# A change to a kernel

A Trainium2 kernel in raw Bass. Each change is traced through the code before it is run; then its result is given, and at the end why.

## The inputs

From the reference program:

~~~python
kernel_name = 'mk_gnn_resnorm_d4_gnn_r16_a645b5'
~~~

The reference program's inputs, by name, type and shape:

~~~text
x: float32 [3125, 64]
src: int32 [100000]
dst: int32 [100000]
edge_attr_4: float32 [100000, 4]
edge_type_9: int32 [100000]
node_vec: float32 [3125]
L0_gnn_Wq: float32 [64, 64]
L0_gnn_bq: float32 [64]
L0_gnn_Wk: float32 [64, 64]
L0_gnn_bk: float32 [64]
L0_gnn_Wv: float32 [64, 64]
L0_gnn_bv: float32 [64]
L0_gnn_Wo: float32 [64, 64]
L0_gnn_bo: float32 [64]
L0_gnn_Wf: float32 [64, 64]
L0_gnn_bf: float32 [64]
L0_gnn_gamma: float32 [64]
L0_gnn_beta: float32 [64]
L1_gnn_W: float32 [64, 64]
L1_gnn_We: float32 [3, 64]
L1_gnn_be: float32 [64]
L1_gnn_Wpre: float32 [192, 64]
L1_gnn_bpre: float32 [64]
L1_gnn_Wpost: float32 [832, 64]
L1_gnn_bpost: float32 [64]
L1_gnn_Wih: float32 [64, 192]
L1_gnn_bih: float32 [192]
L1_gnn_Whh: float32 [64, 192]
L1_gnn_bhh: float32 [192]
L2_gnn_W1a: float32 [64, 128]
L2_gnn_b1a: float32 [128]
L2_gnn_W1b: float32 [128, 128]
L2_gnn_b1b: float32 [128]
L2_gnn_W2a: float32 [128, 128]
L2_gnn_b2a: float32 [128]
L2_gnn_W2b: float32 [128, 128]
L2_gnn_b2b: float32 [128]
L2_gnn_Wlin: float32 [128, 64]
L2_gnn_blin: float32 [64]
L3_gnn_weights: float32 [3, 18, 64, 64]
L3_gnn_biases: float32 [3, 18, 64]
~~~

## The kernel

This version passes the check below. Parts that the changes do not touch are left out, as marked.

~~~python
from contextlib import ExitStack, nullcontext
import concourse.bass as bass
from concourse import mybir
F32 = mybir.dt.float32
BF16 = mybir.dt.bfloat16
I32 = mybir.dt.int32
I16 = mybir.dt.int16
U8 = mybir.dt.uint8
ALU = mybir.AluOpType
ACT = mybir.ActivationFunctionType
X_AXIS = mybir.AxisListType.X
P = 128
N, E, C, R = 3125, 100000, 64, 9
# ... lines 14 to 17 left out
SLOTS = 16
# ... lines 19 to 31 left out
EPS = 1e-5
KV = 2 * C + 3
LREC = 8 * SLOTS
GBUF = SLOTS * KV
OWN = 3 * C + 3
GROUPS = [list(range(g, min(g + 4, NB))) for g in range(0, NB, 4)]
BIASED = 7
PAIRS = [list(range(g, min(g + 2, NB))) for g in range(0, NB, 2)]
def build(nc, a, out):
    dram = lambda name, shape, dt=F32: nc.dram_tensor(name, shape, dt, kind="Internal").ap()
    rec_tab = dram("rec_tab", [E + WSLOTS, REC], I32)
    dst_tab = dram("dst_tab", [E], I32)
    ptr_tab = dram("ptr_tab", [NP])
    sorted_dst = dram("sorted_dst", [E, 1], I32)
    sorted_rec = dram("sorted_rec", [E, REC], I32)
    tmin_tab = dram("tmin_tab", [NROW], I16)
    step_tab = dram("step_tab", [STEPS], I16)
    kv_tab = dram("kv_tab", [NP, KV])
    at_tab = dram("at_tab", [NB, P, NP], BF16)
    at_pack = dram("at_pack", [NB, P, GW], I32)
    own_tab = dram("own_tab", [NP, OWN])
    b_tab = dram("b_tab", [NP, C])
    lin_tab = [dram(f"lin_tab{u}", [STEPS // 2, P, LREC]) for u in range(2)]
    x2_tab = dram("x2_tab", [NP, C])
    h1_tab = dram("h1_tab", [NP, 2 * C])
    cnt_tab = dram("cnt_tab", [NP, R])
    with ExitStack() as ctx:
        sb = lambda name, shape, dt=F32: ctx.enter_context(nc.sbuf_tensor(name, shape, dt))
        sem = lambda name: ctx.enter_context(nc.semaphore(name))
        arena = sb("arena", [P, 26600])
        def at(off, parts, *shape, dt=F32):
            n = 1
            for s in shape:
                n *= s
            v = arena[0:parts, off:off + n]
            if dt != F32:
                v = v.bitcast(dt)
            if len(shape) == 2:
                v = v.rearrange("p (a b) -> p a b", b=shape[1])
            if len(shape) == 3:
                v = v.rearrange("p (a b c) -> p a b c", b=shape[1], c=shape[2])
            return v
        rec_sb = at(0, EP, EW, REC, dt=I32)
        attr_sb = at(7500, EP, EW, 4)
        dst_sb = at(12500, EP, EW, dt=I32)
        src_sb = at(13750, EP, EW, dt=I32)
        typ_sb = at(15000, EP, EW, dt=I32)
        ownN = at(7500, P, NB, OWN)
        binned = at(16250, P, NB, BINS)
        at_least = at(22575, P, NB, BINS + 1)
        pairsN = at(24300, P, NB, NB)
        dstrow = at(19450, P, NB, ROW, dt=I32)
        junk_dve = at(22575, P, NP)
        earlier = at(25150, P, NB, NB)
        junk16 = at(22575, P, NP, dt=BF16).rearrange("p (k n) -> p k n", k=2)
        tminB = at(25775, P, NROW // 2, dt=I16)
        ind3 = at(16250, P, SP_, NB)
        indw = at(23450, P, SP_, NB)
        G = [at(0, P, SLOTS, KV), at(GBUF, P, SLOTS, KV)]
        G1 = [at(0, P, SLOTS, C), at(GBUF, P, SLOTS, C)]
        G3 = [at(0, P, SLOTS, 2 * C), at(GBUF, P, SLOTS, 2 * C)]
        prod = at(2 * GBUF, P, SLOTS, 2 * C)
        weighted = [at(6208, P, SLOTS, C + HEADS), at(21754, P, SLOTS, C + HEADS)]
        ownR = at(7296, P, NB, 3 * C)
        accV = at(12100, P, NB, C + HEADS)
        onehotA = at(19450, P, 4 * GW // 2, dt=BF16).rearrange("p (s c) -> p s c", s=4)
        onehot = at(13800, P, 4 * GW, dt=BF16).rearrange("p (r s c) -> p r s c", r=2, s=4)
        colI = at(18408, P, GW // 2, dt=I16)
        atS = at(16000, P, GW, dt=I32)
        packed = at(16600, P, GW)
        place = at(26190, P, NB, len(DIGITS))
        hsrc = at(19450, ROW, NROW, dt=I32)
        accMx = at(14100, P, NB, C)
        accMn = at(15700, P, NB, C)
        accS = at(17300, P, NB, 2 * C)
        accS1, accS2 = accS[:, :, 0:C], accS[:, :, C:]
        hh = [at(4160 + 4240 * u, P, SLOTS, C) for u in range(2)]
        hsq = [at(5184 + 4240 * u, P, C, SLOTS) for u in range(2)]
        hmax = [at(6352 + 4240 * u, P, C, SLOTS) for u in range(2)]
        hmin = [at(7376 + 4240 * u, P, C, SLOTS) for u in range(2)]
# ... lines 112 to 118 stand in the diff
        square_of = at(12640, P, 9, C)
        scrC = at(21100, P, 9, C)
        atL = [at(NP // 2 * k, P, NP // 2, dt=BF16) for k in range(5)]
        h1R = at(8000, P, NB, 2 * C)
        acc3 = at(11200, P, NB, 2 * C)
        hT = at(14400, P, NP)
        parts2 = at(11200, P, NB * 3 * C // 2, dt=BF16).rearrange("p (b k c) -> p b k c", b=NB, k=3)
        parts3 = at(17600, P, NB * 3 * C, dt=BF16).rearrange("p (b k c) -> p b k c", b=NB, k=3)
        cntR = at(22400, P, NB, 2, R)
        relb = at(15552, P, NB, C)
        cntT = at(22850, BIASED * 2 * R, 4 * P)
        sumL3 = at(23700, P, NB, C)
        rest3 = at(25300, P, 4, 2 * C)
        scr3 = at(25812, P, 4, C)
        T1 = sb("T1", [P, NP])
        T2 = sb("T2", [P, NP])
        agg = T1[:, 0:9 * 4 * C].rearrange("p (b k c) -> p b k c", b=9, k=4)
        unread_squares = T1[:, 0:9 * C].rearrange("p (b c) -> p b c", c=C)
        prodL3 = [at(14400, P, 2 * R * C), T1[:, 13 * P:13 * P + 2 * R * C]]
        acc2 = T2[:, 1024:1024 + NB * C].rearrange("p (b c) -> p b c", c=C)
        ring2 = lambda k, gi, n: T2[:, 1024 * k + GW * (gi % 2):1024 * k + GW * (gi % 2) + P * n]
        xN = sb("xN", [P, NB, C])
        x1R = sb("x1R", [P, NB, C])
        stepW = sb("step_word", [1, STEPS], I16)
        stage = T2[:, 0:NSTAGE * 4 * C].rearrange("p (s b c) -> p s b c", s=NSTAGE, b=2)
        accT = sb("accT", [P, NB, R])
        histo = sb("histo", [P, NB * R])
        rec = [sb(f"rec{u}", [P, SLOTS, REC], I32) for u in range(2)]
        wide = sb("rec_window", [P, WSLOTS, REC], I32)
        win = [sb(f"win{u}", [P, 1], I32) for u in range(2)]
        slotOK = sb("slotOK", [P, NB, SLOTS])
        nitB = sb("nitB", [P, NB])
        digit = [sb(f"digit{u}", [P, SLOTS])[:] for u in range(2)]
        code_in = [sb(f"code_in{u}", [P, SLOTS])[:] for u in range(2)]
        negdigit = [sb(f"negdigit{u}", [P, 4])[:] for u in range(2)]
        negcode = [sb(f"negcode{u}", [P, 4])[:] for u in range(2)]
        codes = sb("codes", [P, NB, 3])
        identB = sb("identB", [P, P], BF16)
        masks = [sb(f"mask{u}", [P, SLOTS])[:] for u in range(2)]
        lin = [sb(f"lin{u}", [P, 8, SLOTS]) for u in range(2)]
        row_of = [lin[u][:, 0].bitcast(I32) for u in range(2)]
        ewm, relation, neg, pos = ([lin[u][:, k] for u in range(2)] for k in (1, 2, 3, 4))
        eam = [lin[u][:, 5:8].rearrange("p k s -> p (k s)").rearrange("p (s k) -> p s k", k=3) for u in range(2)]
        eaT = [sb(f"eaT{u}", [3 * SLOTS, P])[:] for u in range(2)]
        Wshared = sb("Wshared", [P, 2 * R * C])
        Wslots = Wshared[0:3 * SLOTS, 0:SLOTS * C].rearrange("p (s c) -> p s c", c=C)
        Wsixths = Wshared[:].rearrange("p (j n r) -> p j n r", n=C, r=6)
        WeR = sb("WeR", [C, SLOTS, 3])
        score = [sb(f"score{u}", [P, SLOTS, HEADS]) for u in range(2)]
        expd = [sb(f"expd{u}", [P, SLOTS, HEADS]) for u in range(2)]
        red = sb("red", [P, 4 * C])
        rel_hot = sb("rel_hot", [P, SLOTS, R])
        rel_sum = sb("rel_sum", [P, R])
        relF = sb("relF", [P, R])
        oh_lo = sb("oh_lo", [ROW, 2, P, 8], BF16)
        hots = lambda v: v[0:ROW].bitcast(BF16).rearrange("p (c j) -> p c j", j=8)
        oh_hi = [hots(arena[:, o:o + 900]) for o in (1120, 25400)]
        lane_of = hots(arena[:, 12768:12768 + 512])
        code_of = hots(arena[:, 3140:3140 + 900])
        part = at(24000, ROW, NROW)
        code = at(24800, ROW, NROW)
        partB = sb("hist_part", [ROW, NROW], BF16)[:]
        codeB = sb("hist_code", [ROW, NROW], BF16)[:]
        htyp = at(22650, ROW, NROW, dt=I32)
        zerosb = sb("zerosb", [P, GW], BF16)
        edge_sums = sb("edge_sums", [P, 3, NB])
        ident = sb("ident", [P, P])
        nodeI = sb("nodeI", [P, NB], I32)
        nodeF = sb("nodeF", [P, NB])
        slotI = sb("slotI", [P, SLOTS], I32)
        slotF = sb("slotF", [P, SLOTS])
        relI = sb("relI", [P, R], I32)
        laneI = sb("laneI", [P, P], I16)
        codeI = sb("codeI", [P, NB * R], I16)
        gI = sb("gI", [P, SP_], I32)
        gF = sb("gF", [P, SP_])
        triU = sb("triU", [P, P])
        binI = sb("binI", [P, BINS + 1], I32)
        binF = sb("binF", [P, BINS + 1])
        reach = sb("reach", [P, BINS + 1])
# ... lines 199 to 246 left out
        tp = ctx.enter_context(nc.psum_tensor("tp", [P, 2, 512], F32))
# ... lines 248 to 261 left out
        tp_full, tp_evac = sem("tp_full"), sem("tp_evac")
# ... lines 263 to 297 left out
        attrsT_full, attrsT_ready, edge_terms = (sem(n) for n in ("attrsT_full", "attrsT_ready", "edge_terms"))
# ... lines 299 to 330 left out
        TAIL = 4
# ... lines 332 to 387 left out
        S = lambda k: small[:, k, :]
# ... lines 389 to 394 left out
        def _(sp):
# ... lines 396 to 467 left out
            pairs = sp.value_load(totI[0:1, 0:1], min_val=HI + TAIL, max_val=STEPS // 2 - 8)
# ... lines 469 to 487 left out
            pairs = sp.value_load(totI[0:1, 0:1], min_val=HI + TAIL, max_val=STEPS // 2 - 8)
# ... lines 489 to 523 left out
        def _(pool):
# ... lines 525 to 601 left out
            def gather_loop(L, buf, table):
                pairs = pool.value_load(totI[0:1, 0:1], min_val=HI + TAIL, max_val=STEPS // 2 - 8)
# ... lines 604 to 629 left out
            pairs = pool.value_load(totI[0:1, 0:1], min_val=HI + TAIL, max_val=STEPS // 2 - 8)
# ... lines 631 to 686 left out
        def _(pe):
# ... lines 688 to 762 left out
                for c in range(GW // P):
                    last = pe.transpose(tp[:, 0, c * P:(c + 1) * P], packed[:, c * P:(c + 1) * P], ident[:])
                last.then_inc(at_full, 1)
            pe.wait_ge(tp_evac, ring["tp"])
            pe.wait_ge(mm_evac, ring["mm"])
            pe.wait_ge(steps_in, 16)
            pe.wait_ge(oh_ready, 1)
            pe.wait_ge(hist_oh, 1)
            pe.matmul(hist[:, 0:NB * R], zerosb[:, 0:P], zerosb[:, 0:NB * R], start=True, stop=True)
            clear_counts()
            def count_types(g, u):
                pe.wait_ge(hist_oh, g + 2)
                for j in range(8):
                    last = pe.matmul(hist[:, 0:NB * R], oh_lo[:, u, :, j], oh_hi[u][:, :, j],
                                     start=False, stop=True, skip_group_check=True)
                last.then_inc(hist_mm, 1)
            pe.drain().then_inc(at_full, 1)
            pairs = pe.value_load(totI[0:1, 0:1], min_val=HI + TAIL, max_val=STEPS // 2 - 8)
            def step0(i, u):
                if True:
                    word = pe.value_load(stepW[0:1, bass.ds(2 * i + u, 1)], min_val=0, max_val=WMAX)
                    new = word & 32
                    pe.wait_ge(ohA_ready, 2 * i + u + 1)
                    count_slots(onehotA).then_inc(ohA_summed, 1)
                    with pe.If(new > 0):
                        pe.wait_ge(a_copied, finished(word))
                        clear_counts()
                    for q in range(3):
                        pe.wait_ge(oh_ready, 6 * i + 3 * u + q + 2)
                        count_slots(onehot[:, (u + q) % 2]).then_inc(oh_summed, 1)
                    with pe.If(new > 0):
                        transpose_counts(finished(word))
            def attended(g, copied):
                pe.wait_ge(tp_evac, copied)
                product_group([(P, (C * j, C * (j + 1)), [(T1[0:C + 1, sum_cols(b)], Wo[:])])
                               for j, b in enumerate(g)])
            def transpose_front(g):
                k = ring["tp"]
                pe.wait_ge(tp_evac, k)
                for j, b in enumerate(g):
                    last = pe.transpose(tp[0:C, 1, j * P:(j + 1) * P], sR[:, b], ident[:])
                last.then_inc(tp_full, 1)
                ring["tp"] = k + 1
            front = front_pairs(pe)
            with aligned(pe, 0, front) as i:
                for u in range(2):
                    step0(i, u)
            for t in range(2 * TAIL):
                step0(front + t // 2, t % 2)
                if t == 0:
                    pe.wait_ge(sums_done, WV)
                    for g in HALVES[0]:
                        transpose_front(g)
                    attended(GROUPS[0], ring["tp"])
                    attended(GROUPS[1], ring["tp"])
                if t == 2:
                    attended(GROUPS[2], ring["tp"])
            pe.wait_ge(ohA_ready, 2 * pairs + 1)
            count_slots(onehotA).then_inc(ohA_summed, 1)
            transpose_counts(NB)
            pe.wait_ge(at_ready, NB + 1)
            pe.wait_ge(sums_done, WV + 1)
            pe.wait_ge(tp_evac, ring["tp"])
            for gi, g in enumerate(HALVES[1]):
                transpose_group([sR[:, b] for b in g])
                if gi == 1:
                    pe.wait_ge(ones_back, 1)
                if gi:
                    attended(HALVES[1][gi - 1], ring["tp"] - 1)
            attended(HALVES[1][-1], ring["tp"])
            pe.wait_ge(mm_evac, ring["mm"])
            a_and_root = Wabm[:].rearrange("k (t c) -> k t c", c=C)[:, 0:3:2]
            for half, done, parts in zip(HALVES, (X1A, X1), (B_PARTS[0:2], B_PARTS[2:])):
                pe.wait_ge(x_done, done)
                for g in half:
                    transpose_group([x1R[:, b] for b in g])
                pe.wait_ge(tp_evac, ring["tp"])
                for part in parts:
                    product_group([(P, (C * j, C * (j + 1)), [(T2[0:C + 1, cols(b)], Wabm[:, C:2 * C])])
                                   for j, b in enumerate(part)])
# ... lines 843 to 864 stand in the diff
            pe.wait_ge(edges_counted, 1)
            pe.matmul(l3[:, 2, 0:1], ones[:], totF[:, 0:1], start=True, stop=True).then_inc(edges_known, 1)
            front = front_pairs(pe)
            with pe.Fori(HI, front) as i:
                for u in range(2):
                    step1(i, u, False)
            def sums_in(c, b, h):
                return agg[:, b - CHUNKS[c][0][0], 2 * h:2 * h + 2].rearrange("p a c -> p (a c)")
            def transpose_into(bank, aps):
                for j, ap in enumerate(aps):
                    last = pe.transpose(bank[0:ap.shape[1], j * P:(j + 1) * P], ap, ident[:])
                last.then_inc(tp_full, 1)
                ring["tp"] += 1
            def early_transposes(c):
                pe.wait_ge(sums_done, AGG[c])
                pe.wait_ge(mm_evac, MM_AGG[c])
                for h in range(2):
                    if h:
                        pe.wait_ge(act_r, SPREAD + c + 1)
                    for k, g in enumerate(CHUNKS[c]):
                        transpose_into(early_banks[2 * h + k], [sums_in(c, b, h) for b in g])
            def early_mix(c):
                pe.wait_ge(tp_evac, ring["tp"])
                lo = CHUNKS[c][0][0]
                for k, g in enumerate(CHUNKS[c]):
                    for j, b in enumerate(g):
                        for h in range(2):
                            last = pe.matmul(early_banks[k][:, P * j:P * (j + 1)], early_aggT[h][:, cols(b - lo)],
                                             Wagg[:, h].rearrange("p a c -> p (a c)"), start=(h == 0), stop=(h == 1))
# ... lines 894 to 900 stand in the diff
                    early_mix(0)
                if t == 5:
                    early_transposes(1)
                if t == 6:
                    early_mix(1)
                    pe.wait_ge(sums_done, OUT[0])
                    for k, g in enumerate(CHUNKS[0]):
                        transpose_into(early_banks[2 + k], [sR[:, b] for b in g])
            outs = [ring["tp"]]
            def transpose_sums(c):
                pe.wait_ge(sums_done, AGG[c])
                for h in range(2):
                    if h:
                        pe.wait_ge(act_r, SPREAD + c + 1)
                    for g in CHUNKS[c]:
                        transpose_group([sums_in(c, b, h) for b in g])
            def mix_sums(c, copied):
                pe.wait_ge(tp_evac, copied)
                lo = CHUNKS[c][0][0]
                for g in CHUNKS[c]:
                    product_group([(P, (P * j, P * (j + 1)),
                                    [(late_aggT[h][:, cols(b - lo)], Wagg[:, h].rearrange("p a c -> p (a c)"))
                                     for h in range(2)])
                                   for j, b in enumerate(g)])
            def transpose_out(c):
                pe.wait_ge(sums_done, OUT[c])
                for g in CHUNKS[c]:
                    transpose_group([sR[:, b] for b in g])
            def gate_products(c, copied):
                pe.wait_ge(tp_evac, copied)
                for k in range(GATED[c], GATED[c + 1]):
                    if k >= 4:
                        pe.wait_ge(gate_used, k - 3)
                    bank = gate_banks[k % 4]
                    for j, b in enumerate(PAIRS[k]):
                        pe.matmul(bank[:, 4 * C * j:4 * C * (j + 1)], onesB[:], gate_bias[:], start=True, stop=False)
                        last = pe.matmul(bank[:, 4 * C * j:4 * C * (j + 1)], T2[:, cols(b)], Wgate[:],
                                         start=False, stop=True)
                    last.then_inc(gate_full, 1)
            transpose_out(1)
            outs.append(ring["tp"])
            gate_products(0, outs[0])
            gate_products(1, outs[1])
            transpose_sums(2)
            mix_sums(2, ring["tp"])
            transpose_out(2)
            gate_products(2, ring["tp"])
            pe.wait_ge(gate_used, len(PAIRS))
            def conv_begin(c, b):
                n = NB * c + b
                depth = len(conv_banks[c])
                pe.wait_ge(at_in[n % 5], 16 * (n // 5 + 1))
                if n >= 4:
                    pe.wait_ge(conv_evac, NB * c + b - depth + 1)
            def conv_terms(c, b, lo, hi):
                parts = parts3 if c else parts2
                w = parts.shape[2] * parts.shape[3]
                n = NB * c + b
                for t in range(lo, hi):
                    last = pe.matmul(conv_banks[c][b % len(conv_banks[c])][:, 0:w], atL[n % 5][:, cols(t)],
                                     parts[:, t].rearrange("p k c -> p (k c)"), start=(t == 0), stop=(t == NB - 1))
                if hi == NB:
                    last.then_inc(conv_full, 1)
            span = lambda g: slice(g[0] * P, (g[-1] + 1) * P)
            zT, hTs = {}, {}
            def first_z(gi):
                pe.wait_ge(z_done, gi + 1)
                transpose_group([sR[:, b] for b in GROUPS[gi]])
                zT[gi] = ring["tp"]
            def first_a(gi):
                pe.wait_ge(tp_evac, zT[gi])
                product_group([(P, (0, P * len(GROUPS[gi])), [(W1a[:], T1[0:C, span(GROUPS[gi])])])])
            def first_b(gi):
                pe.wait_ge(mm_evac, MM_MLP[0] + 2 * gi + 1)
                n = len(GROUPS[gi])
                product_group([(P, (0, P * n), [(W1b[:], ring2(0, gi, n))])])
            def first_h(gi):
                pe.wait_ge(mm_evac, MM_MLP[0] + 2 * gi + 2)
                transpose_group([hT[:, cols(b)] for b in GROUPS[gi]])
            def second_z(gi):
# ... lines 981 to 1153 left out
        def _(act):
            row = lambda v: v.rearrange("(a n) -> a n", a=1)
            ring = {"tp": 0, "mm": 0, "q": 0}
            def copy_transposed(dst, n, width):
                k = ring["tp"]
                act.wait_ge(tp_full, k + 1)
                act.activation(dst, tp[0:width, k % 2, 0:n], ACT.Copy).then_inc(tp_evac, 1)
# ... lines 1161 to 1204 left out
            act.activation(nv[:], nv[:], ACT.Ln, bias=ones[:, 0:1], accum_out=lsum[:, 0:1]).then_inc(edge_full, 1)
            k = 1 + len(PAIRS)
            act.wait_ge(mm_full, k + 1)
            act.activation(Wabm[0:C], mm[0:C, k % 2, 0:3 * C], ACT.Copy).then_inc(mm_evac, 1)
            def copy_counts(done):
                act.wait_ge(at_full, done)
                act.activation(packed, l3[:, 0, :], ACT.Copy).then_inc(a_copied, 1)
            def copy_tiles(done):
                act.wait_ge(at_out, 16 * done)
                act.wait_ge(at_full, done + 1)
                act.activation(atS, tp[:, 0, :], ACT.Copy).then_inc(at_ready, 1)
# ... lines 1216 to 1218 left out
            pairs = act.value_load(totI[0:1, 0:1], min_val=HI + TAIL, max_val=STEPS // 2 - 8)
            def std(lo=0, hi=NB):
                asked()
                act.activation(S(STD_)[:, lo:hi], S(VAR_)[:, lo:hi], ACT.Sqrt, bias=epsb[:], scale=1.0 / C).then_inc(
                    act_r, 1)
            first, second = ((half[0][0], half[-1][-1] + 1) for half in HALVES)
            def copy_sums_of(g, bank):
# ... lines 1226 to 1228 left out
                act.activation(T1[0:C, lo:lo + P * len(g)], tp[0:C, bank, 0:P * len(g)], ACT.Copy).then_inc(tp_evac, 1)
                ring["tp"] = k + 1
            def step0(i, u):
# ... lines 1232 to 1234 left out
                    act.wait_ge(ohA_summed, 2 * i + u + 1)
                    copy_counts(finished(word))
                act.wait_ge(lin_ready, 2 * i + u + 1)
                act.dma_start(lin_tab[u][bass.ds(i, 1)].rearrange("a p n -> (a p) n"),
                              lin[u][:].rearrange("p k s -> p (k s)")).then_inc(lin_out[u], 16)
                act.wait_ge(score_ready, 2 * i + u + 1)
                act.activation(expd[u][:], score[u][:], ACT.Exp, scale=1.0 / 8.0).then_inc(exp_ready, 1)
                act.wait_ge(ohA_operands, 2 * i + u + 1)
                act.wait_ge(ohA_summed, 2 * i + u + 1)
                for j in range(0, 4, 2):
                    for k in range(2):
                        act.activation(distance[k], colI, ACT.Abs, bias=negcode[u][:, j + k:j + k + 1])
                    act.drain()
                    for k in range(2):
                        last = act.activation(onehotA[:, j + k], distance[k], ACT.Relu,
                                              scale=negdigit[u][:, j + k:j + k + 1],
                                              bias=digit[u][:, SLOTS - 4 + j + k:SLOTS - 3 + j + k])
                    if j == 0:
                        act.drain()
                last.then_inc(ohA_ready, 1)
                with act.If(new > 0):
                    copy_tiles(finished(word))
            front = front_pairs(act)
            with aligned(act, 0, front) as i:
                for u in range(2):
                    step0(i, u)
            for t in range(2 * TAIL):
                step0(front + t // 2, t % 2)
                if t == 0:
                    for g in HALVES[0]:
                        copy_sums_of(g, 1)
                if t == 5:
                    std(*first)
            act.wait_ge(ohA_summed, 2 * pairs + 1)
            copy_counts(NB)
            copy_tiles(NB)
            for gi, g in enumerate(HALVES[1]):
                copy_sums_of(g, ring["tp"] % 2)
                if gi == 1:
                    std(*first)
            MM_A = 2 + len(PAIRS) + len(GROUPS)
            def take_b(k):
                part = B_PARTS[k]
                bank = MM_A + k + (3 if k >= 2 else 0)
                s = slice(part[0], part[-1] + 1)
                act.wait_ge(mm_full, bank + 1)
                act.activation(sR[:, s].rearrange("p b c -> p (b c)"), mm[:, bank % 2, 0:C * len(part)],
                               ACT.Copy).then_inc(mm_evac, 1)
                act.drain().then_inc(ab_done, 1)
            def take_a(gi):
                g = GROUPS[gi]
                bank = MM_A + gi + (2 if gi < 3 else 4)
                s = slice(g[0], g[-1] + 1)
                v = mm[:, bank % 2].rearrange("p (b c) -> p b c", c=2 * C)[:, 0:len(g)]
                act.wait_ge(mm_full, bank + 1)
                act.activation(aR[:, s], v[:, :, 0:C], ACT.Copy)
                act.activation(mpR[:, s], v[:, :, C:], ACT.Copy).then_inc(mm_evac, 1)
            def copy_half(half):
                for g in half:
                    copy_transposed(T2[0:C, g[0] * P:(g[-1] + 1) * P], P * len(g), C)
            copy_half(HALVES[0])
            std(*second)
            for k in range(2):
                take_b(k)
            for gi in range(2):
                take_a(gi)
            std(*second)
            take_a(2)
            copy_half(HALVES[1])
            for k in range(2, 4):
                take_b(k)
            for gi in range(3, NG):
                take_a(gi)
            pairs = act.value_load(totI[0:1, 0:1], min_val=HI + TAIL, max_val=STEPS // 2 - 8)
            def unpack(i):
                act.wait_ge(pack_split, i + 2)
                act.wait_ge(at_stored, 16 * (i + 1))
                sums = lambda k: edge_sums[:, k, bass.ds(i, 1)]
                act.activation(a_un3[:, 0], digits_of(even_sb)[:, 0:3], ACT.Copy, accum_out=sums(0))
                act.activation(a_un3[:, 1], digits_of(odd_sb)[:, 0:3], ACT.Copy, accum_out=sums(1))
# ... lines 1315 to 1327 stand in the diff
                    if more:
                        act.wait_ge(hmin_ready, 2 * i + u + 2)
                        act.dma_start(lin[u][:, 1:].rearrange("p k s -> p (k s)"),
                                      lin_tab[u][bass.ds(i + 1, 1)].rearrange("a p n -> (a p) n")[:, SLOTS:]).then_inc(
                            attrs_in[u], 16)
                if with_unpack:
                    unpack(i)
            act.wait_ge(bias_clear, 1)
            act.dma_start(Wrel[C:], a["L3_gnn_weights"][2].rearrange("r k n -> k r n")).then_inc(rel_in, 16)
            for k in range(BIASED):
                act.dma_start(rel_bias[2 * R * k:2 * R * (k + 1), k], a["L3_gnn_biases"][2]).then_inc(rel_in, 16)
            for j, k in enumerate(("ih", "hh")):
                act.dma_start(gate_rows[:, j], row(a["L1_gnn_b" + k])).then_inc(gate_rows_in, 16)
# ... lines 1341 to 1346 stand in the diff
            def chunk_std(c):
                lo, hi = CHUNKS[c][0][0], CHUNKS[c][-1][-1] + 1
                asked()
                act.activation(agg[:, 0:hi - lo, 3], accS2[:, lo:hi], ACT.Sqrt, bias=epsb[:]).then_inc(act_r, 1)
            def copy_from(bank, dst, n, width):
                k = ring["tp"]
                act.wait_ge(tp_full, k + 1)
                act.activation(dst, bank[0:width, 0:n], ACT.Copy).then_inc(tp_evac, 1)
                ring["tp"] = k + 1
            def early_copies(c):
                lo = CHUNKS[c][0][0]
                for h in range(2):
                    for k, g in enumerate(CHUNKS[c]):
                        copy_from(early_banks[2 * h + k], early_aggT[h][:, (g[0] - lo) * P:(g[-1] + 1 - lo) * P],
                                  P * len(g), P)
            front = front_pairs(act)
            with act.Fori(HI, front) as i:
                for u in range(2):
# ... lines 1365 to 1371 stand in the diff
                    early_copies(0)
                if t == 4:
                    chunk_std(1)
                if t == 5:
                    early_copies(1)
                if t == 6:
                    for k, g in enumerate(CHUNKS[0]):
                        copy_from(early_banks[2 + k], T2[C:2 * C, g[0] * P:(g[-1] + 1) * P], P * len(g), C)
            def copy_sums(c):
                lo = CHUNKS[c][0][0]
                for h in range(2):
                    for g in CHUNKS[c]:
                        copy_transposed(late_aggT[h][:, (g[0] - lo) * P:(g[-1] + 1 - lo) * P], P * len(g), P)
            def copy_out(c):
                for g in CHUNKS[c]:
                    copy_transposed(T2[C:2 * C, g[0] * P:(g[-1] + 1) * P], P * len(g), C)
            def take_gates(c):
                lo = CHUNKS[c][0][0]
                for k in range(GATED[c], GATED[c + 1]):
                    pair = PAIRS[k]
                    b = slice(pair[0] - lo, pair[-1] + 1 - lo)
                    v = gate_banks[k % 4].rearrange("p (b c) -> p b c", c=4 * C)[:, 0:len(pair)]
                    act.wait_ge(gate_full, k + 1)
                    act.activation(gates_rz[c][:, b], v[:, :, 0:2 * C], ACT.Sigmoid)
                    act.activation(gates_n[c][:, b], v[:, :, 2 * C:], ACT.Copy).then_inc(gate_used, 1)
            def square_sums(c):
                asked()
                lo = CHUNKS[c][0][0]
                for b in range(lo, CHUNKS[c][-1][-1] + 1):
                    act.activation(unread_squares[:, b - lo], xN[:, b], ACT.Square, accum_out=S(VAR_)[:, b:b + 1])
                act.drain().then_inc(act_r, 1)
            def chunk_tanh(c):
                s = slice(CHUNKS[c][0][0], CHUNKS[c][-1][-1] + 1)
                asked()
                act.activation(sR[:, s], sR[:, s], ACT.Tanh).then_inc(act_r, 1)
            act.activation(unread[:], epsb[:], ACT.Sigmoid)
            copy_out(1)
            act.wait_ge(sums_done, OUT[1])
            take_gates(0)
            take_gates(1)
            chunk_std(2)
            copy_sums(2)
            chunk_tanh(0)
            chunk_tanh(1)
            copy_out(2)
            take_gates(2)
            square_sums(0)
            square_sums(1)
            chunk_tanh(2)
            std(0, 16)
            std(16, 25)
            def relu(gi, k, dst, n, bias):
                act.wait_ge(mm_full, k + 1)
                act.activation(dst, mm[:, k % 2, 0:n], ACT.Relu, bias=bcol[:, bias:bias + 1]).then_inc(mm_evac, 1)
            def first_z(gi):
                g = GROUPS[gi]
                copy_transposed(T1[0:C, g[0] * P:(g[-1] + 1) * P], P * len(g), C)
            def first_a(gi):
                n = len(GROUPS[gi])
                relu(gi, MM_MLP[0] + 2 * gi, ring2(0, gi, n), P * n, 0)
            def first_b(gi):
                g = GROUPS[gi]
                relu(gi, MM_MLP[0] + 2 * gi + 1, hT[:, g[0] * P:(g[-1] + 1) * P], P * len(g), 1)
            def first_h(gi):
                g = GROUPS[gi]
                copy_transposed(h1R[:, g[0]:g[-1] + 1].rearrange("p b c -> p (b c)"), P * len(g), P)
            for gi in range(NG - 2):
                first_z(gi)
                first_a(gi)
                first_b(gi)
                first_h(gi)
            first_z(NG - 2)
            first_a(NG - 2)
            first_z(NG - 1)
            first_b(NG - 2)
            first_a(NG - 1)
            first_h(NG - 2)
            first_b(NG - 1)
            first_h(NG - 1)
            def copy_single(dst, n, width):
                act.wait_ge(tp_full, ring["tp"] + 1)
                act.activation(dst, tp[0:width, 0, 0:n], ACT.Copy).then_inc(tp_evac, 1)
                ring["tp"] += 1
            act.wait_ge(counts_ready, 1)
            def scale_terms(b):
# ... lines 1457 to 1460 left out
                for k in range(6):
                    r = SIXTH[0] + k
                    last = act.activation(prodL3[side].rearrange("p (c r) -> p c r", c=C)[:, :, r],
                                          rel_banks[bank_of[p, 0, side]][:, 0:6 * C].rearrange("p (c r) -> p c r", c=C)[:, :, k],
                                          ACT.Copy, scale=cntR[:, b].rearrange("p a r -> p (a r)")[:, r:r + 1])
                last.then_inc(l3_usedA, 1)
            def take_bias(q):
                lo, hi = BIASED * q, min(BIASED * (q + 1), NB)
                act.wait_ge(bias_full, q + 1)
                act.activation(relb[:, lo:hi].rearrange("p b c -> p (b c)"), l3[:, q % 3, 0:C * (hi - lo)],
                               ACT.Copy).then_inc(bias_ready, 1)
            for s in range(NB):
                if s == 4:
                    act.wait_ge(cntT_full, 1)
                    rows = 2 * R * (NB - 3 * BIASED)
                    act.activation(cntT[:, 0:3 * P], l3[0:BIASED * 2 * R, 2, 0:3 * P], ACT.Copy)
                    act.activation(cntT[0:rows, 3 * P:], l3[0:rows, 2, 3 * P:], ACT.Copy)
# ... lines 1478 to 1518 left out
        def _(dve):
# ... lines 1520 to 1776 left out
            ts(totI[:, 0:1], totI[:, 0:1], float(HI + TAIL), None, op0=ALU.max)
            d()
            ts(totI[:, 3:4], totI[:, 0:1], -float(TAIL), None, op0=ALU.add)
# ... lines 1780 to 1903 left out
            def step0(i, u):
# ... lines 1905 to 1921 left out
                ts(pos[u], masks[u], 1.0, -BIG, op0=ALU.subtract, op1=ALU.mult)
# ... lines 1923 to 1951 left out
            pairs = dve.value_load(totI[0:1, 0:1], min_val=HI + TAIL, max_val=STEPS // 2 - 8)
            front = front_pairs(dve)
            with aligned(dve, 0, front) as i:
# ... lines 1955 to 2007 left out
            for t in range(2 * TAIL):
                step0(front + t // 2, t % 2)
# ... lines 2010 to 2100 left out
            def step1(i, u, with_hist):
                blk = block_in(word[u])
                h = hh[u]
                wait_rows(LOOP1, u)
                tt(h, G1[u], aR[:, bass.ds(blk, 1), :].to_broadcast([P, SLOTS, C]), ALU.add)
                dve.wait_ge(attrs_in[u], 16 * (i + 1))
                prepare_step(2 * i + u + 1, 1 - u)
                d().then_inc(LOOP1.free, 1)
                tt(h, h, bc(ewm[u], C), ALU.mult)
                tt(rel_hot[:], bc(relation[u], R), bm(relF[:], SLOTS), ALU.is_equal)
                d()
                red_(rel_sum[:], rel_hot[:].rearrange("p s r -> p r s"), X_AXIS, ALU.add)
                d()
                v_ = accT[:, bass.ds(blk, 1), :]
                tt(v_, v_, rel_sum[:].unsqueeze(1), ALU.add)
                dve.wait_ge(edge_terms, 2 * i + u + 1)
                tt(h, h, mm[:].rearrange("p a (s c) -> p (a s) c", c=C), ALU.add).then_inc(h_ready, 1)
                if with_hist:
                    for j in range(2):
                        type_hots(2 * (2 * i + u) + j, j)
                if with_hist and u == 0:
                    dve.wait_ge(pack_in, 16 * (i + 1))
                    dve.wait_ge(pack_cast, i + 1)
                    ts(even_sb, pack_sb, 0x070707, None, op0=ALU.bitwise_and)
                    ts(odd_sb, pack_sb, 3, 0x071F1F, op0=ALU.logical_shift_right, op1=ALU.bitwise_and)
                    ts(top_sb, pack_sb[:, 0:P], 22, 3, op0=ALU.logical_shift_right, op1=ALU.bitwise_and)
                    d().then_inc(pack_split, 1)
                add_step(2 * i + u, 1 - u)
                end_step(u)
            with aligned(dve, 0, HI) as i:
                for u in range(2):
                    step1(i, u, True)
# ... lines 2133 to 2136 left out
            front = front_pairs(dve)
            with dve.Fori(HI, front) as i:
                for u in range(2):
                    step1(i, u, False)
# ... lines 2141 to 2218 left out
            for t in range(2 * TAIL):
                step1(front + t // 2, t % 2, False)
# ... lines 2221 to 2270 left out
            def sum_loop(L, buf, acc, w):
# ... lines 2272 to 2280 left out
                pairs = dve.value_load(totI[0:1, 0:1], min_val=HI + TAIL, max_val=STEPS // 2 - 8)
# ... lines 2282 to 2439 left out
~~~

## The check

Each version is built for the chip and then run in the instruction-level simulator with its race detector on. The run must end, and the outputs must be finite and agree with the reference within bounds. A version can fail by a data race, a semaphore race, a deadlock, NaN or inf, wrong values, a read of memory that it has not written, or a refusal by the build. The simulator fills memory that was never written with NaN and refuses most reads of bytes that still belong to an earlier tile.

## Change 1, to the kernel above

~~~diff
--- before.py
+++ after.py
@@ -112,7 +112,7 @@
         aR = at(20500, P, NB, C)
         mpR = at(22100, P, NB, C)
         sR = at(23700, P, NB, C)
-        early_aggT = [at(1024, P, 8 * P), at(3104, P, 8 * P)]
+        early_aggT = [at(1024, P, 8 * P), at(3128, P, 8 * P)]
         late_aggT = [at(12640, P, 9 * P), at(20500, P, 9 * P)]
         gates_rz = [at(6400, P, 8, 2 * C), at(5184, P, 8, 2 * C), at(14100, P, 9, 2 * C)]
         gates_n = [at(25300, P, 8, 2 * C), at(4160, P, 8, 2 * C), at(15252, P, 9, 2 * C)]
@@ -843,22 +843,26 @@
                 for g in half:
                     product_group([(P, (2 * C * j, 2 * C * (j + 1)), [(T2[0:C + 1, cols(b)], a_and_root)])
                                    for j, b in enumerate(g)])
-            def step1(i, u, with_hist):
+            def turn_attrs(i, u):
                 pe.wait_ge(attrs_in[u], 16 * (i + 1))
                 pe.matmul(tp[0:3 * SLOTS, u, 0:P], eam[u].rearrange("p s k -> p (s k)"), ident[:],
                           start=True, stop=True).then_inc(attrsT_full, 1)
+            def step1(i, u, with_hist, more=True):
                 pe.wait_ge(attrsT_ready, 2 * i + u + 1)
                 pe.wait_ge(h_ready, 2 * i + u + 1)
                 for j in range(2):
                     last = pe.matmul(mm[:, j, :], eaT[u], Wslots[:, 8 * j:8 * j + 8].rearrange("p s c -> p (s c)"),
                                      start=True, stop=True)
                 last.then_inc(edge_terms, 1)
+                if more:
+                    turn_attrs(i + u, 1 - u)
                 if with_hist:
                     for j in range(2):
                         count_types(2 * (2 * i + u) + j, j)
             pe.wait_ge(mm_evac, ring["mm"])
             pe.wait_ge(w_diag, 1)
             pairs = pe.value_load(totI[0:1, 0:1], min_val=HI + TAIL, max_val=STEPS // 2 - 8)
+            turn_attrs(0, 0)
             with aligned(pe, 0, HI) as i:
                 for u in range(2):
                     step1(i, u, True)
@@ -894,7 +898,7 @@
                     last.then_inc(mm_full, 1)
                     ring["mm"] += 1
             for t in range(2 * TAIL):
-                step1(front + t // 2, t % 2, False)
+                step1(front + t // 2, t % 2, False, more=t < 2 * TAIL - 1)
                 if t == 1:
                     early_transposes(0)
                 if t == 2:
@@ -1315,13 +1319,16 @@
                 act.activation(a_un[:, 6 * GW:], digits_of(top_sb)[:, 0], ACT.Copy, accum_out=sums(2))
                 act.drain().then_inc(pack_cast, 1)
                 act.dma_start(at_tab[bass.ds(i, 1)].rearrange("a p n -> (a p) n"), a_un).then_inc(at_stored, 16)
-            def step1(i, u, with_unpack, more=True):
+            def copy_attrs(g, u):
+                act.wait_ge(attrsT_full, g + 1)
+                act.activation(eaT[u], tp[0:3 * SLOTS, u, 0:P], ACT.Copy).then_inc(attrsT_ready, 1)
+            def step1(i, u, with_unpack, more=True, follow=True):
                 if True:
-                    act.wait_ge(attrsT_full, 2 * i + u + 1)
-                    act.activation(eaT[u], tp[0:3 * SLOTS, u, 0:P], ACT.Copy).then_inc(attrsT_ready, 1)
                     act.wait_ge(h_ready, 2 * i + u + 2)
                     act.activation(hsq[u].rearrange("p c s -> p s c"), hh[u], ACT.Square)
                     for dst, bias in ((hmax[u], neg[u]), (hmin[u], pos[u])):
+                        if bias is pos[u] and follow:
+                            copy_attrs(2 * i + u + 1, 1 - u)
                         for s in range(SLOTS):
                             last = act.activation(dst[:, :, s], hh[u][:, s], ACT.Identity, bias=bias[:, s:s + 1])
                     last.then_inc(hmin_ready, 1)
@@ -1341,6 +1348,7 @@
             asked()
             act.activation(S(LOGD_), S(LOGD_), ACT.Ln, bias=ones[:, 0:1]).then_inc(act_r, 1)
             act.activation(unread[:], epsb[:], ACT.Sqrt)
+            copy_attrs(0, 0)
             with aligned(act, 0, HI) as i:
                 for u in range(2):
                     step1(i, u, u == 0)
@@ -1365,7 +1373,7 @@
                     step1(i, u, False)
             act.wait_ge(at_stored, 16 * (NB + 1))
             for t in range(2 * TAIL):
-                step1(front + t // 2, t % 2, False, more=t < 2 * TAIL - 2)
+                step1(front + t // 2, t % 2, False, more=t < 2 * TAIL - 2, follow=t < 2 * TAIL - 1)
                 if t == 0:
                     chunk_std(0)
                 if t == 1:
~~~

### Trace

1. The hunks in order.
 - `early_aggT[1]` moves from arena offset 3104 to 3128, 1024 words per partition.
 - PE: the transpose of `eam[u]` into `tp[0:48, u, 0:P]`, with its `attrs_in[u]` wait and `attrsT_full` increment, leaves the head of `step1` for `turn_attrs`. That is called at each step's end for the next step, and once as `turn_attrs(0, 0)` before the loop.
 - PE tail: `more` is false at t = 7.
 - ACT: `copy_attrs(g, u)` moves from the head of the step to between the `hmax` and `hmin` activations, for step g+1.
 - ACT: `copy_attrs(0, 0)` precedes the loop.
 - ACT tail: `follow` is false at t = 7.

2. Offset 3128. Do its bytes meet live data? It covers 3128 to 4152. KV = 2·64+3 = 131, so GBUF = 16·131 = 2096 and `G1[1]` spans 2096 to 3120. `hh[0]` starts at 4160. So the new range lies between them, clear by 8 words on each side; the old one shared 3104 to 3120 with `G1[1]`. `early_aggT[0]` spans 1024 to 2048. `code_of` (3140 to 4040) overlaps both old and new places; it serves the histogram, whose steps are those with `with_hist` True, i < HI, while `early_copies` run in the tail after DVE's `sums_done`. No live neighbour is hit.

3. Counts, with g = 2i+u. PE's pre-loop call raises `attrsT_full` to 1. Step g calls `turn_attrs(i + u, 1 - u)`: for (0,0) that is (0,1), for (0,1) it is (1,0), for (5,1) it is (6,0). The transpose for step g+1 therefore makes the count g+2. `copy_attrs(2 * i + u + 1, 1 - u)` waits for (g+1)+1 = g+2 and reads bank 1-u = (g+1)%2. These agree. PE in step g waits `attrsT_ready` ≥ g+1: copies 0 to g, the last made in ACT step g-1, or before the loop for g = 0.

4. Loop seams and the end. Step (HI-1, 1) turns (HI, 0), the first step of the `Fori`; step (front-1, 1) turns (front, 0), which is t = 0. In the tail t = 6 turns and copies step 7; t = 7 does neither on either engine. `attrs_in` loads: ACT issues the load for t+2 at the end of t, for t ≤ 5, so step 7's data is issued at t = 5 and awaited by PE at t = 6. Totals match on both engines.

5. Is the data there when asked for? PE at the end of step g waits `attrs_in[1-u]` for step g+1, i.e. 16·(i+1) for (i,1) and 16·(i+2) for (i+1,0). That load is issued at the end of ACT step g-1, which needs nothing later than PE step g-1's turn of g. The very first loads of `lin[0]` and `lin[1]` stand in lines left out; DVE's `dve.wait_ge(attrs_in[u], 16 * (i + 1))` at i = 0 needs both, and ACT's in-step load begins at i+1, so the first ones come from elsewhere.

6. Deadlock question: ACT step g now waits inside the step on PE's turn of g+1. PE step g needs `attrsT_ready` g+1 (ACT step g-1) and `h_ready` g+1 (DVE step g-1 or the initial one), then raises `edge_terms`, then turns. ACT reaches the copy after `h_ready` g+2, which DVE raises after `edge_terms` g+1. The PE turn stands before `count_types` and before `early_transposes`, so in its own step it waits on neither histogram nor `sums_done`. Every arrow points back to an earlier step or to an earlier line of the same step. Before the loop, PE runs `wait_ge(mm_evac, ring["mm"])` and `w_diag`, then turns; ACT's `take_a` calls precede its `copy_attrs(0, 0)`. The writer of `w_diag` is not printed, but PE waited on it ahead of the first turn and ACT's first copy needed that turn in the former code as well. No cycle appears.

7. PSUM bank `tp[g%2]`. The turn of g+1 is in PE step g, after `attrsT_ready` ≥ g+1, so copy g-1, the previous reader of bank (g+1)%2, is complete. ACT may read bank g%2 only up to that count too. At the seam, the turn of step 0 follows `pe.wait_ge(tp_evac, ring["tp"])` in the x1 transposes, and PE step 7 waits `attrsT_ready` 8 more than at t = 0's base before `transpose_out(1)` reuses `tp`. Writer and reader never share a bank unordered, which meets the PSUM rule of the Trainium skill that engines be semaphore-guarded by bank.

8. Can `early_banks` include `tp`? Their definition is left out. Printed uses constrain it: `early_transposes` at t = 1 and t = 5 fill all four, and the former step at t = 2 and t = 6 began with a write to `tp[0]` without a `tp_evac` wait; so `tp[0]` could not be there. At t = 6 banks 2 and 3 are filled again and the former t = 7 wrote `tp[1]` straight after. Banks 0 and 1 hold mix results likewise then. The printed indices also name `tp` (2), `mm` (2), `l3` (at least 3) and `hist` (1), so four banks remain besides `tp` and `mm`. The inference is strong but the line is unseen.

9. `eaT[1-u]` is written in ACT step g. Its last reader is the PE matmul pair of step g-1. ACT has passed `act.wait_ge(h_ready, 2 * i + u + 2)`, which follows `edge_terms` g+1, so those matmuls are complete. Reading happens in PE step g+1 after `attrsT_ready` g+2. Ordered both ways.

10. `lin[u]` overwrite. ACT's load for (i+1, u) at the end of step g replaces `eam[u]`, `neg[u]`, `pos[u]`, `ewm[u]`. PE read `eam[u]` for g before raising `attrsT_full` g+1, which ACT awaited in step g-1. DVE's reads of `ewm` and `relation` precede its `h_ready` increment, and ACT's own reads are closed by `hmin_ready`. For `attrs_in[u]`, the waits of PE and DVE at 16·(i+1) both precede that next increment, so no wait can be met by the wrong load.

11. Removed head wait on ACT: did it guard anything else? The first ACT operation of the step, `Square` of `hh[u]`, keeps its `h_ready` wait, and that also follows DVE's `attrs_in` wait, which covers `neg[u]` and `pos[u]`.

12. Python details: `bias is pos[u]` compares entries of a stored list, built once by `[lin[u][:, k] for u in range(2)]`, so it is true exactly on the second pass, once per step. `last` is still the final `hmin` activation. `16 * (i + u + 1)` on a loop index is the same kind of expression as before. Operands of the moved transpose and copy are unchanged in shape and memory.

13. Weighing: counts, seams, bank reuse, `eaT` reuse and load overwrite all close. The riskiest new access is the turn of g+1 into `tp[(g+1)%2]` while ACT is still in step g; it is closed by `pe.wait_ge(attrsT_ready, 2 * i + u + 1)`. Residual doubt lies in the unseen bank definitions. The forecast is a pass.

Verdict before the run: it passes the check (chance of passing: 88 in 100).

### Result

The version passed the check.

## Why change 1 passed

A near version failed with a data race:

~~~text
RaceCondition: Single-core race (core 0)
READ(arena) without proper synchronization with prior op WRITE(arena) which is Activation instruction #2833, but this READ is only synchronized with Activation instructions through #2829.
Prior Instruction I-8040 : ACT Activation wait:S[tp_full]>=25 out=[dt.float32@arena_set+3104:[[26600, 128], [1, 512]]] in=[dt.float32@l3_set+1024:[[1536, 128], [1, 512]], 0, 1, 0] func=ActivationFunctionType.Copy  update:S[tp_evac]++1
[cut]
~~~

From that version to this one:

~~~diff
--- before.py
+++ after.py
@@ -113,5 +113,5 @@
         mpR = at(22100, P, NB, C)
         sR = at(23700, P, NB, C)
-        early_aggT = [at(1024, P, 8 * P), at(3104, P, 8 * P)]
+        early_aggT = [at(1024, P, 8 * P), at(3128, P, 8 * P)]
         late_aggT = [at(12640, P, 9 * P), at(20500, P, 9 * P)]
         gates_rz = [at(6400, P, 8, 2 * C), at(5184, P, 8, 2 * C), at(14100, P, 9, 2 * C)]
~~~

The risk is the copy that moved. Each `early_copies` runs on ACT at the end of a tail step t and writes `early_aggT[1]`. At 3104 that view began inside `G1[1]`: 2096 + 16·64 = 3120, so 16 words were shared.

In the passing kernel ACT issued the `eaT` copy for step t+1 after those writes. Its `attrsT_ready` led to PE's `edge_terms`, which DVE awaits in step t+1, so DVE's `tt(h, G1[u], ...)` in step t+2 was ordered behind the writes. Now `copy_attrs(2 * i + u + 1, 1 - u)` runs inside step t, ahead of `early_copies`, and that chain no longer covers them.

The near version keeps 3104 and differs in that line only. Its message names an ACT write at `arena_set+3104` and a later READ synchronized with ACT only through #2829, not #2833. The reader is cut; likely it is DVE's read of `G1[1]`.

`at(3128, P, 8 * P)` removes the conflict by place: 3128 to 4152 lies above `G1[1]` and below `hh[0]` at 4160. The rule, that a read overlapping an earlier write needs proper synchronization covering that write, comes from the message; the offsets come from the code.

On a chip. No chip run of this version is shown, and a pass in the simulator leaves that open.

The trace in hindsight. The forecast was right. Step 2 decided it: it found the 16 shared words, 3104 to 3120, and the gap of 8 words on each side of the new range. It did not say why the sharing had become dangerous. Step 11 asked what the removed head wait had guarded and looked only at `Square`, `neg[u]` and `pos[u]`; the moved copy also carried the order between `early_copies` and the reads of `G1[1]`. Step 8 rested on left-out bank definitions; the message shows one such copy reading `l3_set+1024`, which fits its inference, and the pass settles the doubt for the simulator. Whether anything ordered the gathers into `G1[1]` against the old range is not printed.

To carry over. When a signalling copy moves earlier on its engine, list the writes it used to follow and check whether any reader relied on its semaphore to be ordered behind them, above all where two views of one buffer overlap by a few words.
